# A change to a kernel

A Trainium2 kernel in raw Bass for eight cores. Each change is traced through the code before it is run; then its result is given, and at the end why.

## The inputs

From the reference program:

~~~python
kernel_name = 'mk_seq_postln_d1_jaxref_2048_cf7bdc'
def setup_inputs(seed: int = 0):
    np.random.seed(seed)
    _w = jnp.asarray
    def _L0_attn_setup():
        import jax, jax.numpy as jnp
        import numpy as np
        B, S, D = (2, 2048, 2048)
        H, HD = (16, 128)
        SCALE = 1.0 / np.sqrt(HD)
        key = jax.random.key(seed)
        ks = jax.random.split(key, 5)
        return {'Q_input': jax.random.normal(ks[0], (B, S, D), dtype=jnp.float32), 'Wq': jax.random.normal(ks[1], (D, H * HD), dtype=jnp.float32) * D ** (-0.5), 'Wk': jax.random.normal(ks[2], (D, HD), dtype=jnp.float32) * D ** (-0.5), 'Wv': jax.random.normal(ks[3], (D, HD), dtype=jnp.float32) * D ** (-0.5), 'Wo': jax.random.normal(ks[4], (H * HD, D), dtype=jnp.float32) * (H * HD) ** (-0.5)}
    _L0_attn_in = _L0_attn_setup()
    def _L0_ffn_setup():
        import jax, jax.numpy as jnp
        import numpy as np
        DIM_IN = 2048
        DIM_HIDDEN = 8192
        key = jax.random.key(seed)
        k_x, k_g, k_u, k_d = jax.random.split(key, 4)
        s_in = 1.0 / np.sqrt(DIM_IN)
        s_hid = 1.0 / np.sqrt(DIM_HIDDEN)
        x = jax.random.normal(k_x, (4, 2048, DIM_IN), dtype=jnp.float32)
        w_gate = jax.random.uniform(k_g, (DIM_HIDDEN, DIM_IN), jnp.float32, -s_in, s_in)
        w_up = jax.random.uniform(k_u, (DIM_HIDDEN, DIM_IN), jnp.float32, -s_in, s_in)
        w_down = jax.random.uniform(k_d, (DIM_IN, DIM_HIDDEN), jnp.float32, -s_hid, s_hid)
        return {'x': x, 'w_gate': w_gate, 'w_up': w_up, 'w_down': w_down}
    _L0_ffn_in = _L0_ffn_setup()
    _d = {
        "L0_attn_Q_input": _L0_attn_in["Q_input"],
        "L0_attn_Wq": _L0_attn_in["Wq"],
        "L0_attn_Wk": _L0_attn_in["Wk"],
        "L0_attn_Wv": _L0_attn_in["Wv"],
        "L0_attn_Wo": _L0_attn_in["Wo"],
        "L0_ffn_w_gate": _L0_ffn_in["w_gate"],
        "L0_ffn_w_up": _L0_ffn_in["w_up"],
        "L0_ffn_w_down": _L0_ffn_in["w_down"],
    }
    _x0 = _d["L0_attn_Q_input"]
    _d["L0_attn_Q_input"] = jax.random.normal(jax.random.fold_in(jax.random.key(seed), 1), (4, 4096, 2048), dtype=_x0.dtype)
    del _x0
    return _d
~~~

## The kernel

This version passes the check below.

~~~python
import numpy as np
import ml_dtypes
import concourse.bass as bass
import concourse.mybir as mybir
from contextlib import ExitStack
F32 = mybir.dt.float32
BF16 = mybir.dt.bfloat16
I32 = mybir.dt.int32
AF = mybir.ActivationFunctionType
ALU = mybir.AluOpType
AP = bass.AP
D = 2048
T = 2048
KT = 16
H = 16
NB = 4
NPAIR = 1024
PSLOT = 18
VW = 130
TR_AT = 5
Q3_AT = 7
RING = 4
NUNIT = 96
SCALE = float(1.0 / np.sqrt(128.0))
EPS = 1e-5
MAGIC = 1597463007.0
CHUNKS = [0, 4, 1, 5, 2, 6, 3, 7]
SEM_NAMES = [
    "d_id", "d_wkv", "d_wo",
    "d_wq0", "d_wq1", "d_wq2", "d_wq3", "d_wq4", "d_wq5", "d_wq6", "d_wq7",
    "d_xt00", "d_xt01", "d_xt10", "d_xt11", "d_xt20", "d_xt21",
    "d_x0", "d_x1", "d_y1f0", "d_y1f1", "d_y1b",
    "d_y1T0", "d_y1T1", "d_y1T2", "d_y1T3",
    "d_w0", "d_w1", "d_w2", "d_w3",
    "d_r20", "d_r21", "d_r22", "d_r23", "d_r24", "d_r25", "d_r26", "d_r27",
    "d_out0", "d_out1", "d_out2", "d_out3", "d_out4", "d_out5", "d_out6", "d_out7",
    "s_init", "s_k", "s_kf", "s_v", "s_vn", "s_q", "s_qf",
    "s_st", "s_exp", "s_pv", "s_rcp", "s_hn", "s_tr", "s_hoe",
    "s_wo", "s_r1v", "s_bn", "s_ag", "s_nw", "s_y1", "s_y1b",
    "s_gate", "s_up", "s_silu", "s_gated", "s_du", "s_down", "s_r2v",
    "s_bn2", "s_ag2", "s_rst2", "s_y2",
]
def wo_slot(gp):
    gg, o = divmod(gp - 267, 16)
    if gg < 0 or o == 15:
        return gg, ()
    return gg, (0, 1) if o == 0 else (o + 1,)
def last_pairs(gp):
    idx, p = divmod(gp, 16)
    if idx == 0 or p < 2:
        return (gp - 2,) if gp >= 2 else ()
    if p < Q3_AT:
        return ()
    k = 2 * (p - Q3_AT)
    if k > p - 2:
        return (gp - 2,)
    return tuple(idx * 16 + c for c in (k, k + 1) if c <= p - 2)
def build():
    nc = bass.Bass("TRN2", target_bir_lowering=False)
    xt_h = nc.dram_tensor("xt_h", [8 * 128, KT * 512], F32, kind="ExternalInput")
    xn_h = nc.dram_tensor("xn_h", [T, D], F32, kind="ExternalInput")
    wkv_h = nc.dram_tensor("wkv_h", [128, KT * 256], F32, kind="ExternalInput")
    wq_h = nc.dram_tensor("wq_h", [8 * 128, 2 * KT * 128], F32, kind="ExternalInput")
    wo_h = nc.dram_tensor("wo_h", [4 * 128, 4 * D], F32, kind="ExternalInput")
    wf_h = nc.dram_tensor("wf_h", [NUNIT * 128, 4096], F32, kind="ExternalInput")
    id_h = nc.dram_tensor("id_h", [128, 128], BF16, kind="ExternalInput")
    y1f_hbm = nc.dram_tensor("y1f_hbm", [T, D], F32, kind="Internal")
    y1b_hbm = nc.dram_tensor("y1b_hbm", [T, D], BF16, kind="Internal")
    y_h = nc.dram_tensor("y_h", [T, D], F32, kind="ExternalOutput")
    with ExitStack() as ctx:
        E = ctx.enter_context
        QHY = E(nc.sbuf_tensor("QHY", [128, 32768], BF16))
        WB = E(nc.sbuf_tensor("WB", [128, 32768], BF16))
        KV = E(nc.sbuf_tensor("KV", [128, 4096 + 32 * VW], BF16))
        PX = E(nc.sbuf_tensor("PX", [128, 28672], BF16))
        SR = E(nc.sbuf_tensor("SR", [128, 512], F32))
        RC = E(nc.sbuf_tensor("RC", [128, 512], F32))
        IDN = E(nc.sbuf_tensor("IDN", [128, 128], BF16))
        RCP = E(nc.sbuf_tensor("RCP", [128, 8], F32))
        BN1 = E(nc.sbuf_tensor("BN1", [128, 24], F32))
        MV1 = E(nc.sbuf_tensor("MV1", [128, 2], F32))
        BN2 = E(nc.sbuf_tensor("BN2", [128, 192], F32))
        MV2 = E(nc.sbuf_tensor("MV2", [128, 16], F32))
        RS1 = E(nc.sbuf_tensor("RS1", [128, 1], F32))
        RS2 = E(nc.sbuf_tensor("RS2", [128, 8], F32))
        NM2 = E(nc.sbuf_tensor("NM2", [128, 8], F32))
        NVE = E(nc.sbuf_tensor("NVE", [128, 8], F32))
        NTI = E(nc.sbuf_tensor("NTI", [128, 8], I32))
        NTT = E(nc.sbuf_tensor("NTT", [128, 8], F32))
        stA = E(nc.psum_tensor("stA", [128, 1024], F32))
        stB = E(nc.psum_tensor("stB", [128, 1024], F32))
        ho0 = E(nc.psum_tensor("ho0", [128, 512], F32))
        ho1 = E(nc.psum_tensor("ho1", [128, 512], F32))
        hoC = E(nc.psum_tensor("hoC", [128, 512], F32))
        wop = E(nc.psum_tensor("wop", [128, 512], F32))
        S = {n: E(nc.semaphore(n)) for n in SEM_NAMES}
        PXf = PX[:, :].bitcast(F32)
        WBf = WB[:, :].bitcast(F32)
        st2 = (stA, stB)
        ho2 = (ho0, ho1)
        bank = (stA[:, 0:512], stA[:, 512:1024], stB[:, 0:512], stB[:, 512:1024],
                ho0[:, :], ho1[:, :], hoC[:, :], wop[:, :])
        hn = (SR[:, :].bitcast(BF16)[:, 0:512], RC[:, :].bitcast(BF16)[:, 0:512])
        hoCb = hoC[:, :].bitcast(BF16)
        silub = (SR[:, :], RC[:, :])
        def xc(slot, i):
            return PX[:, slot * 8192 + i * 512: slot * 8192 + (i + 1) * 512]
        def wkv(i, v):
            return PX[:, 24576 + i * 256 + v * 128: 24576 + i * 256 + (v + 1) * 128]
        def wq(f, i):
            return WB[:, f * 2048 + i * 128: f * 2048 + (i + 1) * 128]
        def wo(f, a, b):
            return WB[:, f * 2048 + a: f * 2048 + b]
        def qhy(f, a, b):
            return QHY[:, f * 2048 + a: f * 2048 + b]
        def kt_ap(t):
            return KV[:, t * 128:(t + 1) * 128]
        def vn_ap(t):
            return KV[:, 4096 + t * VW: 4096 + t * VW + 129]
        def pt_ap(gp, sub, qt):
            a = (gp % PSLOT) * 1024 + sub * 512 + qt * 128
            return PX[:, a:a + 128]
        def r1(row, a, b):
            o = 9216 + (row % 2) * 2048
            return PXf[:, o + a:o + b]
        Y1B = PX[:, 26624:28672]
        def unit(n, a, b):
            o = (n % RING) * 4096
            return PX[:, o + a:o + b]
        def gated(j, a, b):
            if j < 8:
                return KV[:, j * 1024 + a: j * 1024 + b]
            return PX[:, 18432 + (j - 8) * 1024 + a: 18432 + (j - 8) * 1024 + b]
        def r2(tt, a, b):
            return WBf[:, tt * 2048 + a: tt * 2048 + b]
        block = E(nc.Block())
        @block.gpsimd
        def _(e):
            e.dma_start(PX[:, 24576:28672], wkv_h[:, :]).then_inc(S["d_wkv"], 16)
            for ci, c in enumerate(CHUNKS):
                slot = ci % 3
                if ci >= 3:
                    if CHUNKS[ci - 3] < 4:
                        e.wait_ge(S["s_q"], 16 * (CHUNKS[ci - 3] + 1))
                    else:
                        e.wait_ge(S["s_v"], ci - 2)
                for hf in range(2):
                    e.dma_start(PX[:, slot * 8192 + hf * 4096: slot * 8192 + (hf + 1) * 4096],
                                xt_h[c * 128:(c + 1) * 128, hf * 4096:(hf + 1) * 4096]
                                ).then_inc(S["d_xt%d%d" % (slot, hf)], 16)
                if ci == 0:
                    for j in range(8):
                        e.dma_start(WB[:, j * 4096:(j + 1) * 4096],
                                    wq_h[j * 128:(j + 1) * 128, :]).then_inc(S["d_wq%d" % j], 16)
            e.wait_ge(S["s_q"], 64)
            for j in range(4):
                e.dma_start(WB[:, j * 8192:(j + 1) * 8192],
                            wo_h[j * 128:(j + 1) * 128, :]).then_inc(S["d_wo"], 16)
            for n in range(2 * NUNIT):
                if n == 0:
                    e.wait_ge(S["s_pv"], NPAIR)
                if n >= RING:
                    qq, r = divmod(n - RING, 24)
                    if r < 16:
                        e.wait_ge(S["s_up"], (qq * 16 + r + 1) * 2)
                    elif r % 2 == 0:
                        e.wait_ge(S["s_du"], qq * 4 + (r - 16) // 2 + 1)
                    else:
                        e.wait_ge(S["s_down"], (qq * 4 + (r - 16) // 2 + 1) * 8)
                u = n % NUNIT
                e.dma_start(unit(n, 0, 4096), wf_h[u * 128:(u + 1) * 128, :]
                            ).then_inc(S["d_w%d" % (n % RING)], 16)
        @block.sync
        def _(e):
            e.dma_start(IDN[:, :], id_h[:, :]).then_inc(S["d_id"], 16)
            e.wait_ge(S["s_v"], 8)
            for row in range(2):
                e.dma_start(r1(row, 0, 2048), xn_h[row * 128:(row + 1) * 128, :]
                            ).then_inc(S["d_x%d" % row], 16)
            for row in range(16):
                e.wait_ge(S["s_y1"], row + 1)
                e.dma_start(y1f_hbm[row * 128:(row + 1) * 128, :], r1(row, 0, 2048)
                            ).then_inc(S["d_y1f%d" % (row % 2)], 16)
                e.wait_ge(S["s_y1b"], row + 1)
                e.dma_start(y1b_hbm[row * 128:(row + 1) * 128, :], Y1B
                            ).then_inc(S["d_y1b"], 16)
                e.wait_ge(S["d_y1f%d" % (row % 2)], 16 * (row // 2 + 1))
                if row + 2 < 16:
                    e.dma_start(r1(row, 0, 2048), xn_h[(row + 2) * 128:(row + 3) * 128, :]
                                ).then_inc(S["d_x%d" % (row % 2)], 16)
                if row % 4 == 3:
                    b = row // 4
                    e.wait_ge(S["d_y1b"], 16 * (row + 1))
                    for i in range(KT):
                        e.dma_start(qhy(i, b * 512, (b + 1) * 512),
                                    y1b_hbm[b * 512:(b + 1) * 512, i * 128:(i + 1) * 128],
                                    transpose=True).then_inc(S["d_y1T%d" % b], 16)
            e.wait_ge(S["s_wo"], 48 + 16)
            for tt in range(8):
                e.dma_start(r2(tt, 0, 2048), y1f_hbm[tt * 128:(tt + 1) * 128, :]
                            ).then_inc(S["d_r2%d" % tt], 16)
            for tt in range(8):
                e.wait_ge(S["s_y2"], tt + 1)
                e.dma_start(y_h[tt * 128:(tt + 1) * 128, :], r2(tt, 0, 2048)
                            ).then_inc(S["d_out%d" % tt], 16)
            for tt in range(8):
                e.wait_ge(S["d_out%d" % tt], 16)
                e.dma_start(r2(tt, 0, 2048), y1f_hbm[(8 + tt) * 128:(9 + tt) * 128, :]
                            ).then_inc(S["d_r2%d" % tt], 16)
            for tt in range(8):
                e.wait_ge(S["s_y2"], 8 + tt + 1)
                e.dma_start(y_h[(8 + tt) * 128:(9 + tt) * 128, :], r2(tt, 0, 2048)
                            ).then_inc(S["d_out%d" % tt], 16)
            for tt in range(8):
                e.wait_ge(S["d_out%d" % tt], 32)
        @block.tensor
        def _(e):
            e.wait_ge(S["d_wkv"], 16)
            e.wait_ge(S["d_id"], 16)
            for ci, c in enumerate(CHUNKS):
                slot = ci % 3
                if ci >= 1:
                    e.wait_ge(S["s_kf"], ci)
                for i in range(KT):
                    if i % 8 == 0:
                        e.wait_ge(S["d_xt%d%d" % (slot, i // 8)], 16 * (ci // 3 + 1))
                    mm = e.matmul(ho0[:, :], wkv(i, 0), xc(slot, i),
                                  start=(i == 0), stop=(i == KT - 1))
                mm.then_inc(S["s_k"], 1)
                if ci >= 1:
                    e.wait_ge(S["s_vn"], ci)
                for i in range(KT):
                    for j in range(4):
                        mm = e.matmul(ho1[:, j * 128:(j + 1) * 128],
                                      xc(slot, i)[:, j * 128:(j + 1) * 128], wkv(i, 1),
                                      start=(i == 0 and j == 0), stop=(i == KT - 1),
                                      skip_group_check=True)
                mm.then_inc(S["s_v"], 1)
                if c < 4:
                    for f in range(16):
                        gq = c * 16 + f
                        if c == 0 and f % 2 == 0:
                            e.wait_ge(S["d_wq%d" % (f // 2)], 16)
                        if gq >= 4:
                            e.wait_ge(S["s_qf"], gq - 3)
                        for i in range(KT):
                            mm = e.matmul(bank[gq % 4], wq(f, i), xc(slot, i),
                                          start=(i == 0), stop=(i == KT - 1))
                        mm.then_inc(S["s_q"], 1)
            e.wait_ge(S["s_kf"], 8)
            e.wait_ge(S["s_vn"], 8)
            e.wait_ge(S["s_qf"], 64)
            e.wait_ge(S["s_init"], 1)
            def pv_main(gp):
                idx, p = divmod(gp, 16)
                if p == 0 and idx >= 2:
                    e.wait_ge(S["s_hn"], 2 * (idx - 1))
                for sub in range(2):
                    t = 2 * p + sub
                    for qt in range(3):
                        e.matmul(ho2[idx % 2][:, qt * 129:(qt + 1) * 129],
                                 pt_ap(gp, sub, qt), vn_ap(t),
                                 start=(t == 0 and qt == 0), stop=(t == 31),
                                 skip_group_check=True)
            def pv_last(gp):
                idx, p = divmod(gp, 16)
                if p == 0 and idx >= 1:
                    e.wait_ge(S["s_hoe"], idx)
                for sub in range(2):
                    t = 2 * p + sub
                    mm = e.matmul(hoC[:, 0:129], pt_ap(gp, sub, 3), vn_ap(t),
                                  start=(t == 0), stop=(t == 31))
                mm.then_inc(S["s_pv"], 1)
            def transposes(idx):
                e.wait_ge(S["s_hn"], 2 * (idx + 1))
                for j in range(4):
                    tr = e.transpose(hoCb[:, j * 128:(j + 1) * 128],
                                     hn[idx % 2][:, j * 128:(j + 1) * 128], IDN[:, :])
                tr.then_inc(S["s_tr"], 1)
            def wo_mm(gg, f):
                row, dc = divmod(gg, 4)
                if f == 0:
                    if gg == 0:
                        e.wait_ge(S["d_wo"], 64)
                    if gg % 16 == 0:
                        e.wait_ge(S["s_hoe"], gg + 16)
                    if gg >= 1:
                        e.wait_ge(S["s_r1v"], gg)
                mm = e.matmul(wop[:, :], qhy(f, row * 128, (row + 1) * 128),
                              wo(f, dc * 512, (dc + 1) * 512),
                              start=(f == 0), stop=(f == 15))
                if f == 15:
                    mm.then_inc(S["s_wo"], 1)
            for gp in range(NPAIR):
                idx, p = divmod(gp, 16)
                b, h = divmod(idx, 16)
                if gp >= 2:
                    e.wait_ge(S["s_exp"], gp - 1)
                for sub in range(2):
                    t = 2 * p + sub
                    mm = e.matmul(st2[p % 2][:, sub * 512:(sub + 1) * 512], kt_ap(t),
                                  qhy(h, b * 512, (b + 1) * 512), start=True, stop=True)
                mm.then_inc(S["s_st"], 1)
                if gp >= 2:
                    pv_main(gp - 2)
                for g3 in last_pairs(gp):
                    pv_last(g3)
                if p == TR_AT and idx >= 1:
                    transposes(idx - 1)
                gg, fs = wo_slot(gp)
                for f in fs:
                    wo_mm(gg, f)
            for gp in (NPAIR - 2, NPAIR - 1):
                e.wait_ge(S["s_exp"], gp + 1)
                pv_main(gp)
                for g3 in last_pairs(gp + 2):
                    pv_last(g3)
            for f in range(6, 16):
                wo_mm(47, f)
            e.wait_ge(S["s_hoe"], 63)
            for qt in range(4):
                for f in range(16):
                    if qt == 0 and f == 3:
                        transposes(63)
                    if qt == 0 and f == 15:
                        e.wait_ge(S["s_hoe"], 64)
                    for dc in range(4):
                        bk = (qt % 2) * 4 + dc
                        if f == 0 and qt == 1 and bk == 7:
                            e.wait_ge(S["s_r1v"], 48)
                        if f == 0 and qt >= 2:
                            e.wait_ge(S["s_r1v"], 48 + (qt - 2) * 4 + dc + 1)
                        mm = e.matmul(bank[bk],
                                      qhy(f, 1536 + qt * 128, 1536 + (qt + 1) * 128),
                                      wo(f, dc * 512, (dc + 1) * 512),
                                      start=(f == 0), stop=(f == 15))
                        if f == 15:
                            mm.then_inc(S["s_wo"], 1)
            for blk in range(2):
                e.wait_ge(S["d_y1T%d" % (2 * blk)], 256)
                e.wait_ge(S["d_y1T%d" % (2 * blk + 1)], 256)
                for q in range(4):
                    qq = blk * 4 + q
                    for j in range(16):
                        n = qq * 24 + j
                        e.wait_ge(S["d_w%d" % (n % RING)], 16 * (n // RING + 1))
                        for tc in range(2):
                            pi = (qq * 16 + j) * 2 + tc
                            pr = pi % 4
                            if j < 2:
                                if qq == 0:
                                    e.wait_ge(S["s_r1v"], 48 + (12 if pr < 2 else 16))
                                else:
                                    e.wait_ge(S["s_r2v"], (qq - 1) * 32 + 24 + 2 * pr + 2)
                            else:
                                e.wait_ge(S["s_gated"], pi - 3)
                            ta = blk * 1024 + tc * 512
                            for i in range(KT):
                                mm = e.matmul(bank[2 * pr], unit(n, i * 128, (i + 1) * 128),
                                              qhy(i, ta, ta + 512),
                                              start=(i == 0), stop=(i == KT - 1))
                            mm.then_inc(S["s_gate"], 1)
                            for i in range(KT):
                                mm = e.matmul(bank[2 * pr + 1],
                                              unit(n, 2048 + i * 128, 2048 + (i + 1) * 128),
                                              qhy(i, ta, ta + 512),
                                              start=(i == 0), stop=(i == KT - 1))
                            mm.then_inc(S["s_up"], 1)
                    for dc in range(4):
                        for u in range(2):
                            n = qq * 24 + 16 + dc * 2 + u
                            e.wait_ge(S["d_w%d" % (n % RING)], 16 * (n // RING + 1))
                            if dc == 0:
                                e.wait_ge(S["s_gated"], qq * 32 + 16 * (u + 1))
                            for tt in range(8):
                                if u == 0:
                                    if dc == 0:
                                        e.wait_ge(S["s_gated"], qq * 32 + 28 + tt // 2 + 1)
                                    else:
                                        e.wait_ge(S["s_r2v"], (qq * 4 + dc - 1) * 8 + tt + 1)
                                for hh in range(8):
                                    mm = e.matmul(bank[tt],
                                                  gated(u * 8 + hh, tt * 128, (tt + 1) * 128),
                                                  unit(n, hh * 512, (hh + 1) * 512),
                                                  start=(u == 0 and hh == 0),
                                                  stop=(u == 1 and hh == 7))
                                if u == 1:
                                    mm.then_inc(S["s_down"], 1)
                                elif tt == 7:
                                    mm.then_inc(S["s_du"], 1)
        @block.scalar
        def _(e):
            for gp in range(NPAIR):
                idx, p = divmod(gp, 16)
                e.wait_ge(S["s_st"], gp + 1)
                if gp >= PSLOT:
                    e.wait_ge(S["s_pv"], gp - PSLOT + 1)
                e.activation(PX[:, (gp % PSLOT) * 1024:(gp % PSLOT + 1) * 1024], st2[p % 2][:, :],
                             AF.Exp, scale=SCALE).then_inc(S["s_exp"], 1)
            e.wait_ge(S["s_hoe"], 64)
            for blk in range(2):
                for pl in range(128):
                    pi = blk * 128 + pl
                    e.wait_ge(S["s_gate"], pi + 1)
                    if pi >= 2:
                        e.wait_ge(S["s_gated"], pi - 1)
                    e.activation(silub[pi % 2], bank[2 * (pi % 4)], AF.Silu
                                 ).then_inc(S["s_silu"], 1)
                for tt in range(8):
                    if tt % 4 == 0:
                        e.wait_ge(S["s_rst2"], blk * 2 + tt // 4 + 1)
                    e.activation(r2(tt, 0, 2048), r2(tt, 0, 2048), AF.Identity,
                                 scale=RS2[:, tt:tt + 1], bias=NM2[:, tt:tt + 1]
                                 ).then_inc(S["s_y2"], 1)
        @block.vector
        def _(e):
            e.memset(AP(KV, 4096 + 128, [[4096 + 32 * VW, 128], [VW, 32]]), 1.0
                     ).then_inc(S["s_init"], 1)
            nw = [0]
            def newton(var, y, n):
                ve, ti, t = NVE[:, 0:n], NTI[:, 0:n], NTT[:, 0:n]
                e.tensor_scalar(ve, var, EPS, None, ALU.add).then_inc(S["s_nw"], 1)
                nw[0] += 1
                e.wait_ge(S["s_nw"], nw[0])
                e.tensor_scalar(ti, ve.bitcast(I32), 1, None, ALU.logical_shift_right
                                ).then_inc(S["s_nw"], 1)
                nw[0] += 1
                e.wait_ge(S["s_nw"], nw[0])
                e.tensor_scalar(y.bitcast(I32), ti, -1.0, MAGIC, ALU.mult, ALU.add
                                ).then_inc(S["s_nw"], 1)
                nw[0] += 1
                for _ in range(4):
                    e.wait_ge(S["s_nw"], nw[0])
                    e.tensor_tensor(t, y, y, ALU.mult).then_inc(S["s_nw"], 1)
                    nw[0] += 1
                    e.wait_ge(S["s_nw"], nw[0])
                    e.scalar_tensor_tensor(t, t, -0.5, ve, ALU.mult, ALU.mult
                                           ).then_inc(S["s_nw"], 1)
                    nw[0] += 1
                    e.wait_ge(S["s_nw"], nw[0])
                    e.scalar_tensor_tensor(y, t, 1.5, y, ALU.add, ALU.mult
                                           ).then_inc(S["s_nw"], 1)
                    nw[0] += 1
                e.wait_ge(S["s_nw"], nw[0])
            for ci, c in enumerate(CHUNKS):
                e.wait_ge(S["s_k"], ci + 1)
                e.tensor_copy(KV[:, c * 512:(c + 1) * 512], ho0[:, :]).then_inc(S["s_kf"], 1)
                e.wait_ge(S["s_v"], ci + 1)
                e.tensor_copy(AP(KV, 4096 + 4 * c * VW, [[4096 + 32 * VW, 128], [VW, 4], [1, 128]]),
                              AP(ho1, 0, [[512, 128], [128, 4], [1, 128]])
                              ).then_inc(S["s_vn"], 1)
                if c < 4:
                    for f in range(16):
                        gq = c * 16 + f
                        e.wait_ge(S["s_q"], gq + 1)
                        e.tensor_copy(qhy(f, c * 512, (c + 1) * 512), bank[gq % 4]
                                      ).then_inc(S["s_qf"], 1)
            def ln_row(row):
                e.wait_ge(S["s_bn"], 4 * (row + 1))
                if row >= 1:
                    e.wait_ge(S["s_y1"], row)
                e.bn_aggr(MV1[:, :], BN1[:, :]).then_inc(S["s_ag"], 1)
                e.wait_ge(S["s_ag"], row + 1)
                newton(MV1[:, 1:2], RS1[:, :], 1)
                e.tensor_scalar(r1(row, 0, 2048), r1(row, 0, 2048), MV1[:, 0:1], RS1[:, :],
                                ALU.subtract, ALU.mult).then_inc(S["s_y1"], 1)
                if row >= 1:
                    e.wait_ge(S["d_y1b"], 16 * row)
                e.wait_ge(S["s_y1"], row + 1)
                e.tensor_copy(Y1B, r1(row, 0, 2048)).then_inc(S["s_y1b"], 1)
            def wo_evac(gg):
                row, dc = divmod(gg, 4)
                e.wait_ge(S["s_wo"], gg + 1)
                if dc == 0:
                    e.wait_ge(S["d_x%d" % (row % 2)], 16 * (row // 2 + 1))
                a = r1(row, dc * 512, (dc + 1) * 512)
                e.tensor_tensor(a, wop[:, :], a, ALU.add).then_inc(S["s_r1v"], 1)
                e.wait_ge(S["s_r1v"], gg + 1)
                e.bn_stats(BN1[:, dc * 6:(dc + 1) * 6], a).then_inc(S["s_bn"], 1)
                if dc == 3:
                    ln_row(row)
            def ho_norm(idx):
                r0 = 4 * (idx % 2)
                ho = ho2[idx % 2]
                e.wait_ge(S["s_pv"], 16 * (idx + 1))
                e.reciprocal(RCP[:, r0 + 3:r0 + 4], hoC[:, 128:129]).then_inc(S["s_rcp"], 1)
                e.reciprocal(RCP[:, r0:r0 + 3], AP(ho, 128, [[512, 128], [129, 3]])
                             ).then_inc(S["s_rcp"], 1)
                if idx >= 2:
                    e.wait_ge(S["s_tr"], idx - 1)
                e.wait_ge(S["s_rcp"], 2 * idx + 1)
                e.tensor_scalar(hn[idx % 2][:, 384:512], hoC[:, 0:128],
                                RCP[:, r0 + 3:r0 + 4], None, ALU.mult).then_inc(S["s_hn"], 1)
                e.wait_ge(S["s_rcp"], 2 * idx + 2)
                e.tensor_tensor(hn[idx % 2][:, 0:384].rearrange("p (a b) -> p a b", a=3),
                                AP(ho, 0, [[512, 128], [129, 3], [1, 128]]),
                                AP(RCP, r0, [[8, 128], [1, 3], [0, 128]]),
                                ALU.mult).then_inc(S["s_hn"], 1)
            def ho_back(idx):
                b, h = divmod(idx, 16)
                e.wait_ge(S["s_tr"], idx + 1)
                e.tensor_copy(qhy(h, b * 512, (b + 1) * 512), hoCb[:, 0:512]
                              ).then_inc(S["s_hoe"], 1)
            for gp in range(NPAIR):
                idx, p = divmod(gp, 16)
                b, h = divmod(idx, 16)
                if p == 2 and idx >= 1:
                    ho_norm(idx - 1)
                if p == TR_AT and idx >= 1:
                    ho_back(idx - 1)
                gg, fs = wo_slot(gp)
                if fs and fs[-1] == 15:
                    wo_evac(gg)
            ho_norm(63)
            wo_evac(47)
            ho_back(63)
            for qt in range(4):
                row = 12 + qt
                for dc in range(4):
                    g = qt * 4 + dc
                    e.wait_ge(S["s_wo"], 48 + g + 1)
                    if dc == 0:
                        e.wait_ge(S["d_x%d" % (row % 2)], 16 * (row // 2 + 1))
                    a = r1(row, dc * 512, (dc + 1) * 512)
                    e.tensor_tensor(a, bank[(qt % 2) * 4 + dc], a, ALU.add
                                    ).then_inc(S["s_r1v"], 1)
                    e.wait_ge(S["s_r1v"], 48 + g + 1)
                    e.bn_stats(BN1[:, dc * 6:(dc + 1) * 6], a).then_inc(S["s_bn"], 1)
                ln_row(row)
            for blk in range(2):
                for q in range(4):
                    qq = blk * 4 + q
                    if qq >= 1:
                        e.wait_ge(S["s_down"], qq * 32)
                    for j in range(16):
                        for tc in range(2):
                            pi = (qq * 16 + j) * 2 + tc
                            e.wait_ge(S["s_silu"], pi + 1)
                            e.wait_ge(S["s_up"], pi + 1)
                            if pi == 16:
                                e.wait_ge(S["d_y1f0"], 16 * 8)
                                e.wait_ge(S["d_y1f1"], 16 * 8)
                                e.wait_ge(S["s_y1b"], 16)
                            e.tensor_tensor(gated(j, tc * 512, (tc + 1) * 512), silub[pi % 2],
                                            bank[2 * (pi % 4) + 1], ALU.mult
                                            ).then_inc(S["s_gated"], 1)
                    for dc in range(4):
                        for tt in range(8):
                            dn = (qq * 4 + dc) * 8 + tt
                            e.wait_ge(S["s_down"], dn + 1)
                            if q == 0 and dc == 0:
                                e.wait_ge(S["d_r2%d" % tt], 16 * (blk + 1))
                            a = r2(tt, dc * 512, (dc + 1) * 512)
                            e.tensor_tensor(a, bank[tt], a, ALU.add).then_inc(S["s_r2v"], 1)
                            if q == 3:
                                e.wait_ge(S["s_r2v"], dn + 1)
                                o = (tt * 4 + dc) * 6
                                e.bn_stats(BN2[:, o:o + 6], a).then_inc(S["s_bn2"], 1)
                            if q == 3 and dc == 3:
                                e.wait_ge(S["s_bn2"], blk * 32 + 24 + tt + 1)
                                e.bn_aggr(MV2[:, 2 * tt:2 * tt + 2], BN2[:, tt * 24:(tt + 1) * 24]
                                          ).then_inc(S["s_ag2"], 1)
                            if q == 3 and dc == 3 and tt % 4 == 3:
                                e.wait_ge(S["s_ag2"], blk * 8 + tt + 1)
                                t0 = tt - 3
                                mean = AP(MV2, 2 * t0, [[16, 128], [2, 4]])
                                var = AP(MV2, 2 * t0 + 1, [[16, 128], [2, 4]])
                                newton(var, RS2[:, t0:t0 + 4], 4)
                                e.scalar_tensor_tensor(NM2[:, t0:t0 + 4], mean, -1.0,
                                                       RS2[:, t0:t0 + 4], ALU.mult, ALU.mult
                                                       ).then_inc(S["s_rst2"], 1)
    return nc
def tile_pm(w):
    R, C = w.shape
    n = R // 128
    return np.ascontiguousarray(w.reshape(n, 128, C).transpose(1, 0, 2).reshape(128, n * C))
def make_core_inputs(wq, wk, wv, wo, wg, wu, wd):
    out = {}
    kv = np.stack([wk.reshape(KT, 128, 128), wv.reshape(KT, 128, 128)], axis=2)
    out["wkv_h"] = np.ascontiguousarray(kv.transpose(1, 0, 2, 3).reshape(128, KT * 256))
    out["wq_h"] = np.ascontiguousarray(
        wq.reshape(KT, 128, 8, 2, 128).transpose(2, 1, 3, 0, 4).reshape(8 * 128, 2 * KT * 128))
    out["wo_h"] = np.ascontiguousarray(
        wo.reshape(4, 4, 128, D).transpose(0, 2, 1, 3).reshape(4 * 128, 4 * D))
    gu = np.stack([wg.reshape(4, 16, 128, KT, 128), wu.reshape(4, 16, 128, KT, 128)], axis=2)
    gu = gu.transpose(0, 1, 5, 2, 4, 3).reshape(4, 16, 128, 4096)
    dn = wd.reshape(4, 512, 4, 2, 8, 128).transpose(2, 0, 3, 5, 4, 1).reshape(4, 8, 128, 4096)
    out["wf_h"] = np.ascontiguousarray(
        np.concatenate([gu, dn], axis=1).reshape(NUNIT * 128, 4096))
    out["id_h"] = np.eye(128, dtype=ml_dtypes.bfloat16)
    return out
def make_xt(xb, half):
    other = 1 - half
    xperm = np.concatenate([xb[half * 2048:(half + 1) * 2048],
                            xb[other * 2048:(other + 1) * 2048]], axis=0)
    return np.ascontiguousarray(
        xperm.reshape(8, 512, KT, 128).transpose(0, 3, 2, 1).reshape(8 * 128, KT * 512))
def kernel(L0_attn_Q_input, L0_attn_Wq, L0_attn_Wk, L0_attn_Wv, L0_attn_Wo,
           L0_ffn_w_gate, L0_ffn_w_up, L0_ffn_w_down):
    from concourse.bass_utils import run_bass_kernel_spmd
    x = np.ascontiguousarray(np.asarray(L0_attn_Q_input, dtype=np.float32))
    wq = np.ascontiguousarray(np.asarray(L0_attn_Wq, dtype=np.float32))
    wk = np.ascontiguousarray(np.asarray(L0_attn_Wk, dtype=np.float32))
    wv = np.ascontiguousarray(np.asarray(L0_attn_Wv, dtype=np.float32))
    wo = np.ascontiguousarray(np.asarray(L0_attn_Wo, dtype=np.float32))
    wg = np.ascontiguousarray(np.asarray(L0_ffn_w_gate, dtype=np.float32))
    wu = np.ascontiguousarray(np.asarray(L0_ffn_w_up, dtype=np.float32))
    wd = np.ascontiguousarray(np.asarray(L0_ffn_w_down, dtype=np.float32))
    shared = make_core_inputs(wq, wk, wv, wo, wg, wu, wd)
    in_maps = []
    for core in range(8):
        b, half = core // 2, core % 2
        m = dict(shared)
        m["xt_h"] = make_xt(x[b], half)
        m["xn_h"] = np.ascontiguousarray(x[b, half * 2048:(half + 1) * 2048])
        in_maps.append(m)
    nc = build()
    res = run_bass_kernel_spmd(nc, in_maps, core_ids=list(range(8)))
    out = np.empty((4, 4096, 2048), dtype=np.float32)
    for core in range(8):
        b, half = core // 2, core % 2
        out[b, half * 2048:(half + 1) * 2048] = np.asarray(
            res.results[core]["y_h"], dtype=np.float32)
    return out
~~~

## The check

Each version is built for the chip and then run in the instruction-level simulator with its race detector on. The run must end, and the outputs must be finite and agree with the reference within bounds. A version can fail by a data race, a semaphore race, a deadlock, NaN or inf, wrong values, a read of memory that it has not written, or a refusal by the build. The simulator fills memory that was never written with NaN and refuses most reads of bytes that still belong to an earlier tile.

## Change 1, to the kernel above

~~~diff
--- before.py
+++ after.py
@@ -1,5 +1,4 @@
 import numpy as np
-import ml_dtypes
 import concourse.bass as bass
 import concourse.mybir as mybir
 from contextlib import ExitStack
@@ -17,8 +16,7 @@
 NPAIR = 1024
 PSLOT = 18
 VW = 130
-TR_AT = 5
-Q3_AT = 7
+Q3_AT = 5
 RING = 4
 NUNIT = 96
 SCALE = float(1.0 / np.sqrt(128.0))
@@ -26,7 +24,7 @@
 MAGIC = 1597463007.0
 CHUNKS = [0, 4, 1, 5, 2, 6, 3, 7]
 SEM_NAMES = [
-    "d_id", "d_wkv", "d_wo",
+    "d_hn0", "d_hn1", "d_ht", "d_wkv", "d_wo",
     "d_wq0", "d_wq1", "d_wq2", "d_wq3", "d_wq4", "d_wq5", "d_wq6", "d_wq7",
     "d_xt00", "d_xt01", "d_xt10", "d_xt11", "d_xt20", "d_xt21",
     "d_x0", "d_x1", "d_y1f0", "d_y1f1", "d_y1b",
@@ -35,7 +33,7 @@
     "d_r20", "d_r21", "d_r22", "d_r23", "d_r24", "d_r25", "d_r26", "d_r27",
     "d_out0", "d_out1", "d_out2", "d_out3", "d_out4", "d_out5", "d_out6", "d_out7",
     "s_init", "s_k", "s_kf", "s_v", "s_vn", "s_q", "s_qf",
-    "s_st", "s_exp", "s_pv", "s_rcp", "s_hn", "s_tr", "s_hoe",
+    "s_st", "s_exp", "s_pv", "s_rcp", "s_hn",
     "s_wo", "s_r1v", "s_bn", "s_ag", "s_nw", "s_y1", "s_y1b",
     "s_gate", "s_up", "s_silu", "s_gated", "s_du", "s_down", "s_r2v",
     "s_bn2", "s_ag2", "s_rst2", "s_y2",
@@ -63,7 +61,7 @@
     wq_h = nc.dram_tensor("wq_h", [8 * 128, 2 * KT * 128], F32, kind="ExternalInput")
     wo_h = nc.dram_tensor("wo_h", [4 * 128, 4 * D], F32, kind="ExternalInput")
     wf_h = nc.dram_tensor("wf_h", [NUNIT * 128, 4096], F32, kind="ExternalInput")
-    id_h = nc.dram_tensor("id_h", [128, 128], BF16, kind="ExternalInput")
+    ho_hbm = nc.dram_tensor("ho_hbm", [64 * 512, 128], BF16, kind="Internal")
     y1f_hbm = nc.dram_tensor("y1f_hbm", [T, D], F32, kind="Internal")
     y1b_hbm = nc.dram_tensor("y1b_hbm", [T, D], BF16, kind="Internal")
     y_h = nc.dram_tensor("y_h", [T, D], F32, kind="ExternalOutput")
@@ -75,7 +73,6 @@
         PX = E(nc.sbuf_tensor("PX", [128, 28672], BF16))
         SR = E(nc.sbuf_tensor("SR", [128, 512], F32))
         RC = E(nc.sbuf_tensor("RC", [128, 512], F32))
-        IDN = E(nc.sbuf_tensor("IDN", [128, 128], BF16))
         RCP = E(nc.sbuf_tensor("RCP", [128, 8], F32))
         BN1 = E(nc.sbuf_tensor("BN1", [128, 24], F32))
         MV1 = E(nc.sbuf_tensor("MV1", [128, 2], F32))
@@ -101,7 +98,6 @@
         bank = (stA[:, 0:512], stA[:, 512:1024], stB[:, 0:512], stB[:, 512:1024],
                 ho0[:, :], ho1[:, :], hoC[:, :], wop[:, :])
         hn = (SR[:, :].bitcast(BF16)[:, 0:512], RC[:, :].bitcast(BF16)[:, 0:512])
-        hoCb = hoC[:, :].bitcast(BF16)
         silub = (SR[:, :], RC[:, :])
         def xc(slot, i):
             return PX[:, slot * 8192 + i * 512: slot * 8192 + (i + 1) * 512]
@@ -156,6 +152,11 @@
             for j in range(4):
                 e.dma_start(WB[:, j * 8192:(j + 1) * 8192],
                             wo_h[j * 128:(j + 1) * 128, :]).then_inc(S["d_wo"], 16)
+            for idx in range(64):
+                e.wait_ge(S["s_hn"], 2 * (idx + 1))
+                e.dma_start(AP(ho_hbm, idx * 65536, [[128, 128], [16384, 4], [1, 128]]),
+                            hn[idx % 2].rearrange("p (a b) -> p a b", a=4)
+                            ).then_inc(S["d_hn%d" % (idx % 2)], 16)
             for n in range(2 * NUNIT):
                 if n == 0:
                     e.wait_ge(S["s_pv"], NPAIR)
@@ -172,12 +173,24 @@
                             ).then_inc(S["d_w%d" % (n % RING)], 16)
         @block.sync
         def _(e):
-            e.dma_start(IDN[:, :], id_h[:, :]).then_inc(S["d_id"], 16)
+            def turn_heads(lo, hi):
+                for idx in range(lo, hi):
+                    b, h = divmod(idx, 16)
+                    e.wait_ge(S["d_hn%d" % (idx % 2)], 16 * (idx // 2 + 1))
+                    e.dma_start(qhy(h, b * 512, (b + 1) * 512),
+                                ho_hbm[idx * 512:(idx + 1) * 512, :],
+                                transpose=True).then_inc(S["d_ht"], 16)
             e.wait_ge(S["s_v"], 8)
             for row in range(2):
                 e.dma_start(r1(row, 0, 2048), xn_h[row * 128:(row + 1) * 128, :]
                             ).then_inc(S["d_x%d" % row], 16)
             for row in range(16):
+                if row == 0:
+                    turn_heads(0, 21)
+                elif row < 11:
+                    turn_heads(17 + 4 * row, 21 + 4 * row)
+                elif row == 11:
+                    turn_heads(61, 64)
                 e.wait_ge(S["s_y1"], row + 1)
                 e.dma_start(y1f_hbm[row * 128:(row + 1) * 128, :], r1(row, 0, 2048)
                             ).then_inc(S["d_y1f%d" % (row % 2)], 16)
@@ -216,7 +229,6 @@
         @block.tensor
         def _(e):
             e.wait_ge(S["d_wkv"], 16)
-            e.wait_ge(S["d_id"], 16)
             for ci, c in enumerate(CHUNKS):
                 slot = ci % 3
                 if ci >= 1:
@@ -265,27 +277,23 @@
             def pv_last(gp):
                 idx, p = divmod(gp, 16)
                 if p == 0 and idx >= 1:
-                    e.wait_ge(S["s_hoe"], idx)
+                    e.wait_ge(S["s_hn"], 2 * idx)
                 for sub in range(2):
                     t = 2 * p + sub
                     mm = e.matmul(hoC[:, 0:129], pt_ap(gp, sub, 3), vn_ap(t),
                                   start=(t == 0), stop=(t == 31))
                 mm.then_inc(S["s_pv"], 1)
-            def transposes(idx):
-                e.wait_ge(S["s_hn"], 2 * (idx + 1))
-                for j in range(4):
-                    tr = e.transpose(hoCb[:, j * 128:(j + 1) * 128],
-                                     hn[idx % 2][:, j * 128:(j + 1) * 128], IDN[:, :])
-                tr.then_inc(S["s_tr"], 1)
             def wo_mm(gg, f):
                 row, dc = divmod(gg, 4)
                 if f == 0:
                     if gg == 0:
                         e.wait_ge(S["d_wo"], 64)
                     if gg % 16 == 0:
-                        e.wait_ge(S["s_hoe"], gg + 16)
+                        e.wait_ge(S["d_ht"], 16 * (gg + 15))
                     if gg >= 1:
                         e.wait_ge(S["s_r1v"], gg)
+                if f == 15 and gg % 16 == 0:
+                    e.wait_ge(S["d_ht"], 16 * (gg + 16))
                 mm = e.matmul(wop[:, :], qhy(f, row * 128, (row + 1) * 128),
                               wo(f, dc * 512, (dc + 1) * 512),
                               start=(f == 0), stop=(f == 15))
@@ -305,8 +313,6 @@
                     pv_main(gp - 2)
                 for g3 in last_pairs(gp):
                     pv_last(g3)
-                if p == TR_AT and idx >= 1:
-                    transposes(idx - 1)
                 gg, fs = wo_slot(gp)
                 for f in fs:
                     wo_mm(gg, f)
@@ -317,13 +323,11 @@
                     pv_last(g3)
             for f in range(6, 16):
                 wo_mm(47, f)
-            e.wait_ge(S["s_hoe"], 63)
+            e.wait_ge(S["d_ht"], 16 * 63)
             for qt in range(4):
                 for f in range(16):
-                    if qt == 0 and f == 3:
-                        transposes(63)
                     if qt == 0 and f == 15:
-                        e.wait_ge(S["s_hoe"], 64)
+                        e.wait_ge(S["d_ht"], 16 * 64)
                     for dc in range(4):
                         bk = (qt % 2) * 4 + dc
                         if f == 0 and qt == 1 and bk == 7:
@@ -397,7 +401,8 @@
                     e.wait_ge(S["s_pv"], gp - PSLOT + 1)
                 e.activation(PX[:, (gp % PSLOT) * 1024:(gp % PSLOT + 1) * 1024], st2[p % 2][:, :],
                              AF.Exp, scale=SCALE).then_inc(S["s_exp"], 1)
-            e.wait_ge(S["s_hoe"], 64)
+            e.wait_ge(S["d_hn0"], 16 * 32)
+            e.wait_ge(S["d_hn1"], 16 * 32)
             for blk in range(2):
                 for pl in range(128):
                     pi = blk * 128 + pl
@@ -487,7 +492,7 @@
                 e.reciprocal(RCP[:, r0:r0 + 3], AP(ho, 128, [[512, 128], [129, 3]])
                              ).then_inc(S["s_rcp"], 1)
                 if idx >= 2:
-                    e.wait_ge(S["s_tr"], idx - 1)
+                    e.wait_ge(S["d_hn%d" % (idx % 2)], 16 * (idx // 2))
                 e.wait_ge(S["s_rcp"], 2 * idx + 1)
                 e.tensor_scalar(hn[idx % 2][:, 384:512], hoC[:, 0:128],
                                 RCP[:, r0 + 3:r0 + 4], None, ALU.mult).then_inc(S["s_hn"], 1)
@@ -496,24 +501,16 @@
                                 AP(ho, 0, [[512, 128], [129, 3], [1, 128]]),
                                 AP(RCP, r0, [[8, 128], [1, 3], [0, 128]]),
                                 ALU.mult).then_inc(S["s_hn"], 1)
-            def ho_back(idx):
-                b, h = divmod(idx, 16)
-                e.wait_ge(S["s_tr"], idx + 1)
-                e.tensor_copy(qhy(h, b * 512, (b + 1) * 512), hoCb[:, 0:512]
-                              ).then_inc(S["s_hoe"], 1)
             for gp in range(NPAIR):
                 idx, p = divmod(gp, 16)
                 b, h = divmod(idx, 16)
                 if p == 2 and idx >= 1:
                     ho_norm(idx - 1)
-                if p == TR_AT and idx >= 1:
-                    ho_back(idx - 1)
                 gg, fs = wo_slot(gp)
                 if fs and fs[-1] == 15:
                     wo_evac(gg)
             ho_norm(63)
             wo_evac(47)
-            ho_back(63)
             for qt in range(4):
                 row = 12 + qt
                 for dc in range(4):
@@ -587,7 +584,6 @@
     dn = wd.reshape(4, 512, 4, 2, 8, 128).transpose(2, 0, 3, 5, 4, 1).reshape(4, 8, 128, 4096)
     out["wf_h"] = np.ascontiguousarray(
         np.concatenate([gu, dn], axis=1).reshape(NUNIT * 128, 4096))
-    out["id_h"] = np.eye(128, dtype=ml_dtypes.bfloat16)
     return out
 def make_xt(xb, half):
     other = 1 - half
~~~

### Trace

1. The diff, hunk by hunk.
- `ml_dtypes`, `id_h`, `IDN`, `d_id` and `hoCb` go.
- `TR_AT` goes; `Q3_AT` changes from 7 to 5, so `last_pairs` changes.
- `s_tr` and `s_hoe` go; `d_hn0`, `d_hn1` and `d_ht` come.
- New DRAM tensor `ho_hbm` [32768, 128] BF16.
- gpsimd: 64 stores of `hn[idx % 2]` to `ho_hbm`, before the weight loop.
- sync: `turn_heads` issues 64 transposing DMAs into `qhy`, all on `d_ht`.
- tensor: `transposes` goes; `pv_last` waits `s_hn`; `wo_mm` and the tail wait `d_ht`.
- scalar: the wait before Silu becomes `d_hn0` and `d_hn1` at 512.
- vector: `ho_norm` waits `d_hn*`; `ho_back` goes.

2. Does `last_pairs` still issue every pair once? For idx>=1: p=0,1 give pairs 14, 15 of the head before; p=2..4 give none; p=5 gives 0,1; p=6 gives 2,3; p=7 gives 4,5; p=8 has k=6, which gives 6 only; p=9 has k=8>7, so gp-2=7; p=15 gives 13. The tail calls with 1024 and 1025 give 1022 and 1023. Each pair appears once and in order. Exp runs at most 18 pairs ahead and the backlog is smaller than before, so the slot waits are met.

3. Layout of the round trip. The store places partition p, block a, column c at row a*128+p, column c of the head's 512x128 slab (offset idx*65536, strides 128, 16384, 1). The transpose gives `qhy` [c, a*128+p]. The old path gave `out[c, j*128+p]`. These agree. The data is BF16, the destination is SBUF and the issuer is SP, all of which the Trainium skill asks of a DMA transpose. No other engine issues transposes, so there is one transposing stream.

4. Is `hn` reused too early? Slot idx%2 is rewritten by `ho_norm(idx)` after `d_hn` >= 16*(idx//2). For idx=2 that is 16, the store of head 0; for idx=63 it is 496, the stores of 1,3,...,61, which number 31. Each store of one parity is issued after `s_hn` of its head, and that head's normalization waited for the earlier store of that parity. So one DMA is in flight per semaphore and the count is exact. Silu overwrites SR and RC after both reach 512.

5. Is `hoC` reused too early? Its readers are the reciprocal of column 128 and the `tensor_scalar`, both before `s_hn` reaches 2*idx, which `pv_last` at p==0 awaits. At the tail, banks 4..7 are first written in qt=1, after `d_ht` >= 1024, the full total, which needs `ho_norm(63)`. The removed `s_hoe` waits leave no PSUM hole.

6. Does `turn_heads` overwrite live queries? Head idx's transpose follows `d_hn`, thus `s_hn`, thus `s_pv` >= 16*(idx+1), thus all its exps and score matmuls. Its queries are dead.

7. Can the sync queue block the rest? Row r needs head 20+4r (normalized near gp 338+64r) before it stores y1 and loads x row r+2. Vector needs that x at gp 409+64r, and Y1B from row r free at about 393+64r. Wo group 16 (gp 523) needs heads to 30; those lie in row 3, reached after row 2's `s_y1` at gp 457. Group 32 (gp 779) needs heads to 46, in row 7, after row 6's y1 at gp 713. Heads 61..63 follow row 10, before `s_y1` >= 12. Every dependency precedes its consumer, so no cycle.

8. Now `d_ht`. It is one semaphore for 64 DMAs, `transpose=True).then_inc(S["d_ht"], 16)`. Inside `turn_heads` the only wait is `e.wait_ge(S["d_hn%d" % (idx % 2)], ...)`; nothing waits for the previous transpose. Can an intermediate wait be met by another head's increments? At gp=267 (gg=0, f=0) the tensor queue waits 16*15 = 240, meaning heads 0..14. Head 15's last `pv_last` is issued at gp=257, before that wait, so vector, gpsimd and sync can issue head 15's transpose without waiting on anything the tensor queue does at 267.

9. So transposes 14 and 15 may both be in flight. The Trainium skill's DMA page states that each participating engine adds 1 independently, that completion is not FIFO per issuing engine, and that two DMAs in flight sharing one semaphore can let a wait pass before the earlier has landed. A value of 240 can hence be 14 full heads plus 16 increments split between heads 14 and 15. The wait does not identify head 14.

10. Does the second wait close it? At f=15 of gg=0 (gp 267+14=281) the wait is 256, heads 0..15. Head 16's last PV is issued at gp 273 and its normalization belongs to vector's gp 274. `turn_heads(0, 21)` goes straight on to head 16. So 256 also can be reached with head 16's increments while head 15 is incomplete. The same holds for 496, 512, 752 and 768, and for 16*63 = 1008, beside which head 63's transpose may be running. Only 1024 is a total that no later increment can feed.

11. Could timing or order elsewhere save these? Ten gps separate head 15's `pv_last` from the wait, which makes an early pass unlikely in one run, but no semaphore edge makes head 15's issue follow head 14's completion. Head idx depends on `d_hn` of its own parity, and `hn` is released by stores, not by transposes. The other DMA semaphores avoid this: `d_wo` and `d_y1T` are awaited only at totals, `d_y1b` is serialized through Y1B, and `d_r2`, `d_out`, `d_wq` and `d_w` are split per buffer.

12. Weighing. Layout, slot reuse, PSUM reuse and progress close. The fault is the shared `d_ht` with intermediate thresholds, first met at the wait for 240 (or 256). The ambiguity exists on the semaphore itself, before any stale `qhy` read need occur, so a semaphore race is forecast ahead of the data race it implies; values would probably be right if the checker treated one queue's completions as ordered.

Verdict before the run: it fails with a semaphore race (chance of passing: 17 in 100).

### Result

The version failed with a semaphore race.

~~~text
SemaphoreRace: PE (I-5681) waits for semaphore $102 d_ht >= 240, which can be met by SP (I-596) (incremented it to 16), SP (I-598) (incremented it to 32), SP (I-600) (incremented it to 48), SP (I-602) (incremented it to 64), SP (I-604) (incremented it to 80), SP (I-606) (incremented it to 96), SP (I-608) (incremented it to 112), SP (I-610) (incremented it to 128), SP (I-612) (incremented it to 144), SP (I-614) (incremented it to 160), SP (I-616) (incremented it to 176), SP (I-618) (incremented it to 192), SP (I-620) (incremented it to 208), SP (I-622) (incremented it to 224), SP (I-624) (incremented it to 240) and also by SP (I-598) (incremented it to 32), SP (I-600) (incremented it to 48), SP (I-602) (incremented it to 64), SP (I-604) (incremented it to 80), SP (I-606) (incremented it to 96), SP (I-608) (incremented it to 112), SP (I-610) (incremented it to 128), SP (I-612) (incremented
~~~

## Trying a fix

Steps 8 to 10 found this: PE's wait for `d_ht` >= 240 can be met by SP (I-596) to (I-624), or by a set starting at (I-598); the message is cut there. Each transpose must follow its predecessor's full count, which also cures 256 through 1008.

~~~diff
--- before.py
+++ after.py
@@ -178,4 +178,6 @@
                     b, h = divmod(idx, 16)
                     e.wait_ge(S["d_hn%d" % (idx % 2)], 16 * (idx // 2 + 1))
+                    if idx >= 1:
+                        e.wait_ge(S["d_ht"], 16 * idx)
                     e.dma_start(qhy(h, b * 512, (b + 1) * 512),
                                 ho_hbm[idx * 512:(idx + 1) * 512, :],
~~~

Transpose idx is issued only after `d_ht` holds 16*idx, so every later increment is ordered after those that an intermediate wait counted, and 240 means heads 0 to 14. The added wait depends only on transposes already issued, so it adds no cycle. The `d_hn0` and `d_hn1` counts are already exact. What remains is a data race or a wrong layout in the new round trip, hidden until now; the traced edges make that unlikely. Chance of passing: 88 in 100.

The patched version passed the check.

The run confirms that waiting for `16 * idx` before each transpose after the first closes the fault; the patched version was not run on a chip. It adds more order than needed: no two head transposes overlap any more, not even where no threshold lies between them. "Each transpose must follow its predecessor's full count" is too strong: a separate semaphore for each block's head 15, with the thresholds recounted, would close the totals too.

## Why change 1 failed

The deciding rule is on the Trainium skill's DMA page: completion is not FIFO per issuing engine, and two DMAs in flight on one semaphore can pass a wait early. Before the change `s_hoe` stood here, incremented by the Vector engine's copies in `ho_back`, each behind its own `s_tr` wait.

By that page a chip would be exposed too: a Wo matmul could read `qhy` before the transpose had landed (not run).

The trace in hindsight. Steps 8 and 9 decided it, and both hold. The result settles step 12's question whether the checker treats one queue's completions as ordered: for the count of this wait on `d_ht` it does not. The message reports only the first wait; the further thresholds in step 10 recount correctly from the code but were not run separately. The patched version keeps all of them and makes each exact, since the next transpose is issued only after the count before it is full.

To carry over. When engine copies counted by a semaphore are replaced by DMAs, check at each intermediate threshold that every later DMA on that semaphore is ordered after the wait or after the completion of the DMAs that the threshold counts; if one is ordered after neither, the count does not identify which DMAs have landed.
